# Quantized decoder layer: self-attention, cross-attention and a top-two expert FFN

A Trainium2 kernel in raw Bass, and a series of changes to it. Each change is traced through the code, then its result is given.

The kernel runs a decoder layer batch by batch: each pass of `batch` in `pipeline` walks 25 iterations on PE, ACT, DVE and Pool, interleaving the attention of batch n, the cross-attention of batch n - 1 and the layer norm and QKV projection of batch n + 1. PE fills eight PSUM banks, ACT and DVE drain them, and Pool does affine steps, residual additions and the splitting of expert weights into a high and a low part. The sync queue loads `x_in`, `ctx_in`, the residual and early weight pieces, and stores each finished batch. Semaphores order everything: `filled` and `drained` count bank uses through the class `Uses`, and named semaphores such as `normed`, `affine_done` and `x1_ready` count events per batch. After the batches the tokens are routed, and the expert FFN runs over tiles of 128 slots.

## The inputs

The reference program's inputs, by name, type and shape:

~~~text
x: float32 [8, 224, 512]
ctx_1024: float32 [8, 750, 512]
mask_BxS2_bk0: bool [8, 750]
L0_attn_qkv_w: float32 [768, 512]
L0_attn_qkv_alpha: float32 [768, 1]
L0_attn_bias_q: float32 [1, 16, 1, 1]
L0_attn_bias_k: float32 [1, 16, 1, 1]
L0_attn_q_alpha: float32 [1, 16, 1, 1]
L0_attn_q_zp: float32 [1, 16, 1, 1]
L0_attn_k_alpha: float32 [1, 16, 1, 1]
L0_attn_k_zp: float32 [1, 16, 1, 1]
L0_attn_v_alpha: float32 [1, 16, 1, 1]
L0_attn_v_zp: float32 [1, 16, 1, 1]
L0_attn_attn_alpha: float32 [1, 16, 1, 1]
L0_attn_attn_zp: float32 [1, 16, 1, 1]
L0_attn_proj_w: float32 [512, 256]
L0_attn_proj_b: float32 [512]
L0_attn_proj_alpha: float32 [512, 1]
L0_xattn_Wq: float32 [512, 32]
L0_xattn_bq: float32 [32]
L0_xattn_Wk: float32 [512, 32]
L0_xattn_bk: float32 [32]
L0_xattn_Wv: float32 [512, 32]
L0_xattn_bv: float32 [32]
L0_xattn_Wout: float32 [512, 512]
L0_xattn_bout: float32 [512]
L0_ffn_gamma: float32 [512]
L0_ffn_beta: float32 [512]
L0_ffn_Wr: float32 [512, 8]
L0_ffn_br: float32 [8]
L0_ffn_W1: float32 [8, 512, 2048]
L0_ffn_b1: float32 [8, 2048]
L0_ffn_W2: float32 [8, 2048, 512]
L0_ffn_b2: float32 [8, 512]
~~~

## The kernel

This version passes the check below. Parts that the changes do not touch are left out, as marked.

~~~python
from contextlib import ExitStack
import concourse.bass as bass
from concourse import mybir
F32 = mybir.dt.float32
F16 = mybir.dt.float16
BF16 = mybir.dt.bfloat16
I32 = mybir.dt.int32
U32 = mybir.dt.uint32
U8 = mybir.dt.uint8
ALU = mybir.AluOpType
ACT = mybir.ActivationFunctionType
AX = mybir.AxisListType
EPS_LN = 1e-5
EPS_SIGMA = 1e-8
MAGIC = 12582912.0
Q4 = (-8.0, 7.0)
Q8 = (-128.0, 127.0)
MASKED = -1e-32
class Uses:
    def __init__(self, order):
        self.bank, self.nth, self.per_batch = {}, {}, {}
        for name, bank in order:
            self.bank[name] = bank
            self.nth[name] = self.per_batch.get(bank, 0)
            self.per_batch[bank] = self.nth[name] + 1
    def before(self, name, n):
        return n * self.per_batch[self.bank[name]] + self.nth[name]
    def upto(self, name, n):
        return n * self.per_batch[self.bank[name]] + self.nth[name] + 1
def decoder_layer(nc, A, out, scr):
    BATCH, SEQ, DIM = A["x"].shape
    CTX = A["ctx"].shape[1]
    O3 = A["qkv_w"].shape[0]
    CH = O3 // 3
    HEADS = A["q_alpha"].shape[1]
    HD = CH // HEADS
    PT = SEQ // 2
    TILES = BATCH * 2
    C4 = DIM // 128
    OC = O3 // 128
    XD = A["Wq"].shape[1]
    XREP = DIM // XD
    KC = 6
    KT = CTX // KC
    EXPERTS, _, FF = A["W1"].shape
    SCALE = float(HD) ** -0.5
    INV_SQRT_DIM = float(DIM) ** -0.5
    assert PT == 112 and KT == 125 and DIM == 512 and HD == 16 and XD == 32 and EXPERTS == 8
    SLOT = 128
    PICKS = 2 * BATCH * SEQ
    FFN_TILES = PICKS // SLOT + EXPERTS
    FC = FF // 128
    PIECE = C4 * 128 + DIM
    NSTAGE = 2
    EACH = 2
    ATT = 16
    STEPS = ATT + 8
    SRING, PRING = 2, 3
    CTXT_AT = {0: 0, 1: 1, 4: 2, 8: 3, 10: 4, 11: 5}
    KV_AT = {12: 0, 14: 1}
    KVN_AT, COV_AT = 16, 18
    XT_AT = {2: 0, 3: 1}
    QKV_AT = {5: 0, 6: 1, 7: 2}
    CLIP_AT, VN_AT = 8, 9
    SPLIT_AT = {9: 0, 20: 1}
    EARLY = EACH * (BATCH - 2)
    order = []
    for q in range(STEPS):
        if q < ATT:
            order.append((("s", q), q % SRING))
        if 3 <= q < ATT + 3:
            order.append((("pt", q - 3), 2 + (q - 3) % 2))
        if q in (4, 12):
            order.append((("o", q // 8), 4))
        if q in (13, 21):
            order.append((("oT", q // 8 - 1), 3))
        if q in (14, 22):
            order.append((("pj", q // 8 - 1), 2))
    order += [(u, 5) for u in (("x2T", 0), ("x2T", 1), "q2", "y", "var", "qn", ("st", 0), ("st", 1), ("st", 2), "av",
                               "hT", ("wo", 0), ("wo", 1), ("x4T", 0), ("x4T", 1), "lg")]
    order += [(("ctxT", k), 6) for k in range(KC)] + [(u, 6) for u in (("kv", 0), ("kv", 1), "kvN", "C")]
    order += [(u, 7) for u in (("xT", 0), ("xT", 1), ("qkv", 0), ("qkv", 1), ("qkv", 2), "vN")]
    U = Uses(order)
    with ExitStack() as ctx:
        def sb(name, shape, dt):
            return ctx.enter_context(nc.sbuf_tensor(name, shape, dt))
        def sem(name):
            return ctx.enter_context(nc.semaphore(name))
        B = [ctx.enter_context(nc.psum_tensor(f"bank{i}", [128, 512], F32)) for i in range(8)]
        filled = [sem(f"filled{i}") for i in range(8)]
        drained = [sem(f"drained{i}") for i in range(8)]
        ident = sb("ident", [128, 128], F32)
        ident16 = sb("ident16", [128, 128], F16)
        ones16 = sb("ones16", [128, 128], F16)
        onesf = sb("onesf", [128, 128], F32)
        tri16 = sb("tri16", [128, 128], F16)
        powm = sb("powm", [128, 2], F32)
        nmagic = sb("nmagic", [128, 1], F32)
        powh = sb("powh", [128, 2], F32)
        heads_of = sb("heads_of", [HEADS, 2, 128], F32)
# ... lines 101 to 143 left out
        WORK_WORDS = 9220
        class Region:
            def __init__(self, whole):
                self.whole, self.at = whole, 0
            def take(self, parts, n, dt=F32):
                words = n if dt in (F32, I32, U32) else (n + 1) // 2
                t = self.whole[0:parts, self.at:self.at + words]
                self.at += words
                assert self.at <= self.whole.shape[1], self.at
                return t if dt == F32 else t.bitcast(dt)
        lent = Region(w_exp[:, 1].rearrange("p a f n -> p (a f n)").bitcast(F32))
        ctx_in = lent.take(KT, KC * DIM).rearrange("p (k c) -> p k c", k=KC)
        ctxT = lent.take(128, C4 * CTX).rearrange("p (c k) -> p c k", c=C4)
        x_in = lent.take(PT, 2 * DIM).rearrange("p (j c) -> p j c", j=2)
        xn = lent.take(PT, 2 * DIM).rearrange("p (j c) -> p j c", j=2)
        xh = lent.take(128, C4 * SEQ, F16).rearrange("p (c t) -> p c t", c=C4)
        xl = lent.take(128, C4 * SEQ, F16).rearrange("p (c t) -> p c t", c=C4)
        kvT = lent.take(2 * XD, CTX)
        raw_at, q_at = lent.at, KC * DIM
        uq = lent.take(128, OC * SEQ).rearrange("p (o t) -> p o t", o=OC)
        Pb = lent.take(128, PRING * 2 * SEQ).rearrange("p (r h t) -> p r h t", r=PRING, h=2)
        Eb = lent.take(128, PRING * 2 * SEQ).rearrange("p (r h t) -> p r h t", r=PRING, h=2)
        x2n = lent.take(PT, 2 * DIM).rearrange("p (j c) -> p j c", j=2)
        x2T = lent.take(128, C4 * SEQ).rearrange("p (c t) -> p c t", c=C4)
        o32 = lent.take(PT, CH)
        oT = lent.take(128, CH // 128 * PT).rearrange("p (c t) -> p c t", c=CH // 128)
        work = sb("work", [128, WORK_WORDS], F32)
        own = Region(work[:, :])
# ... lines 172 to 180 left out
        def tokens_last(region):
            return region.take(128, 2 * SEQ, F16).rearrange("p (o t) -> p o t", o=2)
        def tokens_first(region):
            return region.take(PT, 2 * CH, F16).rearrange("p (j c) -> p j c", j=2)
# ... lines 185 to 217 left out
        idxf = own.take(PT, 4).rearrange("p (j e) -> p j e", j=2)
        prep = Region(lent.whole[:, raw_at:])
        qkv_raw = prep.take(128, OC * DIM).rearrange("p (t c) -> p t c", t=OC)
        wout_raw = prep.take(128, XREP * XD // 128 * DIM).rearrange("p (t c) -> p t c", t=DIM // 128)
        proj_raw = prep.take(128, DIM // 128 * CH).rearrange("p (t c) -> p t c", t=DIM // 128)
        prep2 = Region(lent.whole[:, q_at:q_at + C4 * CTX])
        qkv_int = prep2.take(128, OC * DIM, F16).rearrange("p (t c) -> p t c", t=OC)
        proj_int = prep2.take(128, DIM // 128 * CH).rearrange("p (t c) -> p t c", t=DIM // 128)
        ffn = Region(work[:, :])
        xg = ffn.take(128, 2 * DIM, F16)
        xgT = ffn.take(128, 8 * 128, F16).rearrange("p (c t) -> p c t", c=8)
        h32 = ffn.take(128, 2 * 512).rearrange("p (r n) -> p r n", r=2)
        hTh = ffn.take(128, FC * 128, F16).rearrange("p (f t) -> p f t", f=FC)
        hTl = ffn.take(128, FC * 128, F16).rearrange("p (f t) -> p f t", f=FC)
        ysb = ffn.take(128, DIM)
        marks = ffn.take(PT, TILES * EXPERTS, F16)
        cum = [ffn.take(PT, TILES * EXPERTS).rearrange("p (t e) -> p t e", t=TILES) for _ in range(2)]
        cnt = ffn.take(PT, TILES * EXPERTS).rearrange("p (t e) -> p t e", t=TILES)
        slot_of = ffn.take(PT, TILES * EXPERTS).rearrange("p (t e) -> p t e", t=TILES)
        prod = ffn.take(PT, TILES * 2 * EXPERTS).rearrange("p (t k e) -> p t k e", t=TILES, k=2)
        posf = ffn.take(PT, TILES * 2).rearrange("p (t k) -> p t k", t=TILES)
        tot_i = ffn.take(PT, EXPERTS, I32)
        tl = ffn.take(PT, EXPERTS)
        ends = [ffn.take(PT, EXPERTS) for _ in range(2)]
        base = ffn.take(PT, EXPERTS)
        base_row = ffn.take(PT, EXPERTS)
        zsel = ffn.take(EXPERTS, EXPERTS)
        zsum = ffn.take(EXPERTS, 1)
        tile_no = ffn.take(1, FFN_TILES * (EXPERTS - 1)).rearrange("p (t e) -> p t e", e=EXPERTS - 1)
        past = ffn.take(1, FFN_TILES * (EXPERTS - 1)).rearrange("p (t e) -> p t e", e=EXPERTS - 1)
        expert_f = ffn.take(1, FFN_TILES)
        b1raw = ffn.take(128, 128)
        NOUT = 2
        fin = Region(work[:, :])
        y0 = fin.take(PT, NOUT * DIM).rearrange("p (r c) -> p r c", r=NOUT)
        y1 = fin.take(PT, NOUT * DIM).rearrange("p (r c) -> p r c", r=NOUT)
        rs = fin.take(PT, NOUT * DIM).rearrange("p (r c) -> p r c", r=NOUT)
        oo = fin.take(PT, NOUT * DIM).rearrange("p (r c) -> p r c", r=NOUT)
        crow = fin.take(2 * EXPERTS, DIM)
        coefT = stage[0:2 * EXPERTS].rearrange("p s n -> p (s n)")[:, 0:TILES * PT].rearrange("p (t n) -> p t n", t=TILES)
        coef = sb("coef", [PT, TILES, 2 * EXPERTS], F32)
        ssum = sb("ssum", [PT, TILES], F32)
        pos = sb("pos", [PT, TILES, 2], U32)
        zero_at = sb("zero_at", [EXPERTS, 1], U32)
        tile_tab = sb("tile_tab", [1, EXPERTS + 1], I32)
        expert_of = sb("expert_of", [1, FFN_TILES], I32)
        b1T = sb("b1T", [128, EXPERTS * FC], F32)
        xs_back = lent.whole[0:PT, 0:TILES * DIM].bitcast(F16).rearrange("p (t c) -> p t c", t=TILES)
        loaded = sem("loaded")
        consts = sem("consts")
        prep_v = sem("prep_v")
        prep_p = sem("prep_p")
        ctx_loaded = sem("ctx_loaded")
        x_loaded = sem("x_loaded")
        stats = [sem(f"stats{k}") for k in range(4)]
        eps_added = [sem(f"eps_added{k}") for k in range(4)]
        rstd_ready = [sem(f"rstd_ready{k}") for k in range(4)]
        normed = [sem(f"normed{k}") for k in range(4)]
        xpb_ready = sem("xpb_ready")
        xh_ready = sem("xh_ready")
        kvc_ready = sem("kvc_ready")
        qkv_ready = sem("qkv_ready")
        vz_ready = sem("vz_ready")
        nb_ready = sem("nb_ready")
        exp_done = sem("exp_done")
        ra_ready = sem("ra_ready")
        affine_done = sem("affine_done")
        p_ready = sem("p_ready")
        av_done = sem("av_done")
        x1_ready = sem("x1_ready")
        x1b_ready = sem("x1b_ready")
        sg_ready = sem("sg_ready")
        diag_ready = sem("diag_ready")
        res_ready = sem("res_ready")
        xn4_ready = sem("xn4_ready")
        xsh_ready = sem("xsh_ready")
        xs_ready = sem("xs_ready")
        res_stored = sem("res_stored")
        xs_stored = sem("xs_stored")
        mlg_ready = sem("mlg_ready")
        pe_ready = sem("pe_ready")
        picked = sem("picked")
        va = sem("va")
        vb = sem("vb")
        xr_loaded = sem("xr_loaded")
        zero_filled = sem("zero_filled")
        piece_loaded = [sem(f"piece_loaded{k}") for k in range(NSTAGE)]
        high_done = sem("high_done")
        split_done = sem("split_done")
        b1_loaded = sem("b1_loaded")
        marked = sem("marked")
        routed = sem("routed")
        back_loaded = sem("back_loaded")
        scattered = sem("scattered")
        xg_loaded = sem("xg_loaded")
        xT_filled = sem("xT_filled")
        xT_ready = sem("xT_ready")
        h_filled = sem("h_filled")
        relu_done = sem("relu_done")
        hh_ready = sem("hh_ready")
        hs_ready = sem("hs_ready")
        y_filled = sem("y_filled")
        y_drained = sem("y_drained")
        y_stored = sem("y_stored")
        crow_loaded = sem("crow_loaded")
        b2_loaded = sem("b2_loaded")
        coef_filled = sem("coef_filled")
        coefT_ready = sem("coefT_ready")
        res_loaded = [sem(f"res_loaded{r}") for r in range(NOUT)]
        y_gathered = [sem(f"y_gathered{r}") for r in range(NOUT)]
        c_filled = sem("c_filled")
# ... lines 329 to 335 left out
        VA_STEPS, VB_STEPS, VC_STEPS, VX_STEPS = 3, 2 * ATT, 12, 1
        PREP_V = 5
        CONSTS = 24
# ... lines 339 to 350 left out
        def load_piece(sp, e, f, k):
            sp.dma_start(stage[:, k, 0:C4 * 128].rearrange("p (e f c m) -> p e f c m", e=1, f=1, c=C4),
                         w1_all[:, bass.ds(e, 1), bass.ds(f, 1)]).then_inc(piece_loaded[k], 16)
            sp.dma_start(stage[:, k, C4 * 128:PIECE].unsqueeze(1).unsqueeze(1),
                         w2_all[:, bass.ds(e, 1), bass.ds(f, 1)]).then_inc(piece_loaded[k], 16)
        def row(name):
            v = A[name]
            return v.rearrange("c u -> u c") if len(v.shape) == 2 else v.rearrange("(u c) -> u c", u=1)
        def col(name):
            return A[name].rearrange("(c u) -> c u", u=1)
        def over(v, parts):
            return v.to_broadcast([parts, v.shape[1]])
        def wait_apart(eng, *waits):
            waits = [(s, eng.to_reg(value)) for s, value in waits]
            eng.wait_ge(loaded, LOADED)
            for s, value in waits:
                eng.wait_ge(s, value)
# ... lines 368 to 393 left out
        LOADED = 16 * len(loads)
        def splits(n):
            return not isinstance(n, int) or n < BATCH - 2
        def pipeline(eng, early, late, context, cross, project):
            def batch(n, b, first=False, last=False):
                for q in range(STEPS + 1):
                    if q < STEPS:
                        early(q, n, b)
                    if q > 0:
                        context(q - 1, n, b)
                        if not first:
                            cross(q - 1, n - 1, 1 - b)
                        if not last:
                            project(q - 1, n + 1, 1 - b)
                    if q < STEPS:
                        late(q, n, b)
            for q in range(STEPS):
                project(q, 0, 0)
            batch(0, 0, first=True)
            with eng.Fori(0, (BATCH - 2) // 2) as m:
                batch(2 * m + 1, 1)
                batch(2 * m + 2, 0)
            batch(BATCH - 1, 1, last=True)
            for q in range(STEPS):
                cross(q, BATCH - 1, 1)
        @block.sync
        def _(sp):
            for k, (dst, src) in enumerate(loads):
                with nc.allow_non_contiguous_dma(reason="small parameter vectors"):
                    sp.dma_start(dst, src).then_inc(loaded, 16)
            def load_x(n):
                sp.dma_start(x_in.unsqueeze(1), x_rows[:, bass.ds(n, 1)]).then_inc(x_loaded, 16)
            def load_ctx(n):
                sp.dma_start(ctx_in.unsqueeze(1), ctx_rows[:, bass.ds(n, 1)]).then_inc(ctx_loaded, 16)
            def load_residual(n):
                sp.dma_start(xpb.unsqueeze(1), x_rows[:, bass.ds(n, 1)]).then_inc(xr_loaded, 16)
            def store_batch(n, b):
                sp.wait_ge(res_ready, n + 1)
                sp.dma_start(res_rows[:, bass.ds(n, 1)], x1s[b].unsqueeze(1)).then_inc(res_stored, 16)
                sp.wait_ge(xs_ready, n + 1)
                sp.dma_start(xs_rows[:, bass.ds(n, 1)], xs.unsqueeze(1)).then_inc(xs_stored, 16)
            def load_early(i):
                for k in range(EACH):
                    sp.wait_ge(split_done, i)
                    load_piece(sp, 0, i + k, k)
            def batch(n, b, more_x=True, more=True, before=True):
                if more_x:
                    sp.wait_ge(normed[0], n + 2)
                    load_x(n + 2)
                if before and more:
                    load_early(EACH * (n - 1))
                if more:
                    last = ("ctxT", KC - 1)
                    sp.wait_ge(filled[U.bank[last]], U.upto(last, n))
                    load_ctx(n + 1)
                if before:
                    store_batch(n - 1, 1 - b)
                if more:
                    sp.wait_ge(x1_ready, 2 * (n + 1))
                    load_residual(n + 1)
            load_x(0)
            load_ctx(0)
            load_residual(0)
            sp.wait_ge(consts, CONSTS)
            sp.dma_start(xg_all, zeros16.unsqueeze(1).to_broadcast([SLOT, FFN_TILES + 2, 2 * DIM])).then_inc(zero_filled, 16)
            sp.wait_ge(normed[0], 1)
            load_x(1)
            batch(0, 0, before=False)
            with sp.Fori(0, (BATCH - 4) // 2) as m:
                batch(2 * m + 1, 1)
                batch(2 * m + 2, 0)
            batch(BATCH - 3, 1)
            batch(BATCH - 2, 0, more_x=False)
            batch(BATCH - 1, 1, more_x=False, more=False)
            store_batch(BATCH - 1, 1)
            for i in range(EARLY, FC, EACH):
                load_early(i)
            sp.wait_ge(res_stored, 16 * BATCH)
            sp.wait_ge(xs_stored, 16 * BATCH)
            sp.wait_ge(picked, BATCH)
            sp.dma_start(xs_back, xs_all).then_inc(back_loaded, 16)
            sp.dma_start(b1raw, A["b1"].rearrange("e (f p) -> (e f) p", p=128)).then_inc(b1_loaded, 16)
            with sp.Fori(1, EXPERTS) as e:
                with sp.Fori(0, FC // NSTAGE) as i:
                    for k in range(NSTAGE):
                        sp.wait_ge(split_done, e * FC + i * NSTAGE + k - (NSTAGE - 1))
                        load_piece(sp, e, i * NSTAGE + k, k)
            sp.wait_ge(y_stored, 16 * FFN_TILES)
            sp.dma_start(crow[EXPERTS:2 * EXPERTS, :], A["b2"]).then_inc(b2_loaded, 16)
            with sp.Fori(0, TILES // NOUT) as i:
                for r in range(NOUT):
                    sp.wait_ge(c_drained, NOUT * i)
# ... lines 486 to 492 left out
        def _(pool):
# ... lines 494 to 502 left out
            g.memset(powh[:, :], 0.5).then_inc(consts, 1)
            g.memset(kneg[:, :], 0.0).then_inc(consts, 1)
            g.memset(kvN[:, :, 2 * XD:2 * XD + 1], 1.0).then_inc(consts, 1)
            g.iota(iota8[:, :], pattern=[[1, EXPERTS]], base=0, channel_multiplier=0,
                   allow_small_or_imprecise_dtypes=True).then_inc(consts, 1)
            g.iota(parity_i[:, :], pattern=[[1, 1]], base=0, channel_multiplier=1).then_inc(consts, 1)
            pool.wait_ge(consts, 13)
            g.memset(kneg[0:XD, :], -1.0 / CTX).then_inc(consts, 1)
            g.affine_select(out=ident[:, :], in_=ident[:, :], compare_op=ALU.not_equal, fill=1.0, base=0,
                            pattern=[[-1, 128]], channel_multiplier=1).then_inc(consts, 1)
            g.affine_select(out=tri16[:, :], in_=tri16[:, :], compare_op=ALU.is_ge, fill=0.0, base=-1,
                            pattern=[[1, 128]], channel_multiplier=-1).then_inc(consts, 1)
            g.affine_select(out=heads_of[:, :, :], in_=heads_of[:, :, :], compare_op=ALU.is_ge, fill=0.0,
                            base=0, pattern=[[128, 2], [1, 128]], channel_multiplier=-HD).then_inc(consts, 1)
            pool.wait_ge(consts, 17)
            g.affine_select(out=heads_of[:, :, :], in_=heads_of[:, :, :], compare_op=ALU.is_ge, fill=0.0,
                            base=HD - 1, pattern=[[-128, 2], [-1, 128]], channel_multiplier=HD).then_inc(consts, 1)
            for a in range(128 // XD):
                g.affine_select(out=sel32[:, :], in_=sel32[:, :], compare_op=ALU.not_equal, fill=1.0,
                                base=-XD * a, pattern=[[-1, XD]], channel_multiplier=1).then_inc(consts, 1)
                pool.wait_ge(consts, 19 + a)
            g.tensor_copy(ident16[:, :], ident[:, :]).then_inc(consts, 1)
            g.memset(zeros16, 0.0).then_inc(consts, 1)
            pool.wait_ge(loaded, LOADED)
            def rstd_of(k, n):
                wait_apart(pool, (stats[k], n + 1))
                g.tensor_scalar(ve[:, k], mv[:, k, :, 1], EPS_LN, None, ALU.add).then_inc(eps_added[k], 1)
                pool.wait_ge(eps_added[k], n + 1)
                g.tensor_tensor(rstd[:, k], ve[:, k], powm[0:PT, :], ALU.pow).then_inc(rstd_ready[k], 1)
            def split_piece(w, f, i):
                k = f % NSTAGE
                wait_apart(pool, (piece_loaded[k], 32 * i + 32))
                g.tensor_scalar(w[:, 0, f, :], stage[:, k, :], 1.0, 0.0, ALU.mult, ALU.add).then_inc(high_done, 1)
                pool.wait_ge(high_done, NSTAGE * i + k + 1)
                g.tensor_tensor(w[:, 1, f, :], stage[:, k, :], w[:, 0, f, :], ALU.subtract).then_inc(split_done, 1)
            def project(q, n, b):
                if q == 0:
                    rstd_of(0, n)
            def context(q, n, b):
                pass
            def early(q, n, b):
                if q == 1:
                    pool.wait_ge(xr_loaded, 16 * (n + 1))
                    for j in range(2):
                        last = g.tensor_tensor(xpb[:, j], xpb[:, j], projb[:, :], ALU.add)
                    last.then_inc(xpb_ready, 1)
                if q in (15, 23):
                    if q == 15:
                        pool.wait_ge(xpb_ready, n + 1)
                    u = ("pj", q // 8 - 1)
                    pool.wait_ge(drained[U.bank[u]], U.upto(u, n))
                    j = q // 8 - 1
                    g.tensor_tensor(x1s[b][:, j], x1s[b][:, j], xpb[:, j], ALU.add).then_inc(x1_ready, 1)
            def late(q, n, b):
                q -= 1
                if 0 <= q < ATT:
                    if q >= PRING:
                        u = ("pt", q - PRING)
                        pool.wait_ge(filled[U.bank[u]], U.upto(u, n))
                    wait_apart(pool, (ra_ready, n * ATT + q + 1))
                    for h in range(2):
                        H = 2 * (q % 8) + h
                        last = g.tensor_scalar(Pb[0:PT, q % PRING, h], Eb[0:PT, q % PRING, h],
                                               ra[:, q, h:h + 1], zH[:, H:H + 1], ALU.mult, ALU.add)
                    last.then_inc(affine_done, 1)
            def cross(q, n, b):
                if q == 0:
                    rstd_of(1, n)
                if q == 1:
                    pool.wait_ge(x1_ready, 2 * (n + 1))
                    for j in range(2):
                        last = g.tensor_tensor(x2[:, j], x1s[b][:, j], boutb[:, :], ALU.add)
                    last.then_inc(x1b_ready, 1)
# ... lines 576 to 602 left out
            def split_expert(e, place, first):
                if not first:
                    done = pool.value_load(tile_tab[0:1, bass.ds(e - 1, 1)], min_val=0, max_val=FFN_TILES)
                    wait_apart(pool, (y_filled, done))
                for f in range(FC):
                    split_piece(w_exp[:, place], f, e * (FC // NSTAGE) + f // NSTAGE)
# ... lines 609 to 623 left out
        def _(act):
# ... lines 625 to 627 left out
            def open_(u, n):
                act.wait_ge(filled[U.bank[u]], U.upto(u, n))
                return B[U.bank[u]]
            def copy_out(u, n, dst, src):
                act.wait_ge(filled[U.bank[u]], U.upto(u, n))
                s.activation(dst, src, ACT.Copy).then_inc(drained[U.bank[u]], 1)
            def project(q, n, b):
                if q in XT_AT:
                    j = XT_AT[q]
                    bank = open_(("xT", j), n)
                    s.activation(xh[:, :, j * PT:(j + 1) * PT], bank[:, 0:4 * PT].rearrange("p (c t) -> p c t", c=C4),
                                 ACT.Copy).then_inc(xh_ready, 1)
                if q in QKV_AT:
                    p = QKV_AT[q]
                    bank = open_(("qkv", p), n)
                    for o in (2 * p, 2 * p + 1):
                        last = s.activation(uq[:, o], bank[:, o % 2 * SEQ:(o % 2 + 1) * SEQ], ACT.Identity,
                                            bias=biasB[:, o:o + 1], scale=scaleA[:, o:o + 1])
                    last.then_inc(drained[7], 1)
                if q == VN_AT:
                    copy_out("vN", n, vNs[b], B[7][0:PT, 0:CH].bitcast(F16).rearrange("p (j c) -> p j c", j=2))
            def context(q, n, b):
                if q in CTXT_AT and CTXT_AT[q] % 2 == 0:
                    k = CTXT_AT[q]
                    copy_out(("ctxT", k), n, ctxT[:, :, k * KT:(k + 1) * KT],
                             B[6][:, 0:4 * KT].rearrange("p (c t) -> p c t", c=C4))
                if q in KV_AT:
                    h = KV_AT[q]
                    bank = open_(("kv", h), n)
                    s.activation(kvT[:, h * CTX // 2:(h + 1) * CTX // 2], bank[0:2 * XD, 0:CTX // 2], ACT.Identity,
                                 bias=bkv[:, 0:1], accum_out=ksum[:, h:h + 1]).then_inc(drained[6], 1)
                if q == KVN_AT:
                    copy_out("kvN", n, kvN[:, :, 0:2 * XD], B[6][0:KT, 0:KC * 2 * XD].rearrange("p (k d) -> p k d", k=KC))
# ... lines 661 to 670 left out
            def late(q, n, b):
                if q < ATT:
# ... lines 673 to 677 left out
                    for h in range(2):
                        H = 2 * (q % 8) + h
# ... lines 680 to 722 left out
            def load_xg(i):
                act.dma_start(xg.unsqueeze(1), xg_all[:, bass.ds(i, 1)]).then_inc(xg_loaded, 16)
# ... lines 725 to 747 left out
        def _(pe):
            t = nc.tensor
            def close(mm, u):
                mm.then_inc(filled[U.bank[u]], 1)
            def open_(u, n):
                pe.wait_ge(drained[U.bank[u]], U.before(u, n))
                return B[U.bank[u]]
# ... lines 755 to 776 left out
            def project(q, n, b):
                if q in XT_AT:
                    j = XT_AT[q]
                    if j == 0:
                        pe.wait_ge(normed[0], n + 1)
                    bank = open_(("xT", j), n)
                    for c in range(C4):
                        last = t.transpose(bank[:, c * PT:(c + 1) * PT], xn[:, j, c * 128:(c + 1) * 128], ident[0:PT, 0:PT])
                    close(last, ("xT", j))
                if q in QKV_AT:
                    p = QKV_AT[q]
                    bank = open_(("qkv", p), n)
                    for o in (2 * p, 2 * p + 1):
                        for c in range(C4):
                            for part in (xh, xl):
                                last = t.matmul(bank[:, o % 2 * SEQ:(o % 2 + 1) * SEQ], wT[:, c, o * 128:(o + 1) * 128],
                                                part[:, c], start=(c == 0 and part is xh), stop=(c == C4 - 1 and part is xl))
                    close(last, ("qkv", p))
                if q == VN_AT:
                    pe.wait_ge(qkv_ready, n + 1)
                    bank = open_("vN", n)
                    for j in range(2):
                        for o in range(2):
                            last = t.transpose(bank[0:PT, :].bitcast(F16)[:, j * CH + o * 128:j * CH + (o + 1) * 128],
                                               vTs[b][:, o, j * PT:(j + 1) * PT], ident16[:, :])
                    close(last, "vN")
            def context(q, n, b):
                if q in CTXT_AT:
                    k = CTXT_AT[q]
                    if k == 0:
                        pe.wait_ge(ctx_loaded, 16 * (n + 1))
                    bank = open_(("ctxT", k), n)
                    for c in range(C4):
                        last = t.transpose(bank[:, c * KT:(c + 1) * KT], ctx_in[:, k, c * 128:(c + 1) * 128],
                                           ident[0:KT, 0:KT])
                    close(last, ("ctxT", k))
                if q in KV_AT:
                    h = KV_AT[q]
                    bank = open_(("kv", h), n)
                    for c in range(C4):
                        last = t.matmul(bank[0:2 * XD, 0:CTX // 2], wkv[:, c, :],
                                        ctxT[:, c, h * CTX // 2:(h + 1) * CTX // 2], start=(c == 0), stop=(c == C4 - 1))
                    close(last, ("kv", h))
                if q == KVN_AT:
                    wait_apart(pe, (drained[6], U.before("kvN", n)), (kvc_ready, n + 1))
                    for k in range(KC):
                        last = t.transpose(B[6][0:KT, k * 2 * XD:(k + 1) * 2 * XD], kvT[:, k * KT:(k + 1) * KT],
                                           ident[0:2 * XD, 0:2 * XD])
                    close(last, "kvN")
                if q == COV_AT:
                    bank = open_("C", n)
                    for k in range(KC):
                        last = t.matmul(bank[0:XD, 0:XD], kvN[:, k, 0:XD], kvN[:, k, 0:XD], start=(k == 0), stop=(k == KC - 1))
                    close(last, "C")
            def early(q, n, b):
                pass
            def late(q, n, b):
# ... lines 834 to 851 left out
                if 4 <= q < ATT + 4:
# ... lines 853 to 859 left out
                    for h in range(2):
                        H = 2 * (r % 8) + h
# ... lines 862 to 886 left out
            def cross(q, n, b):
                if q in (2, 3):
                    j = q - 2
                    if j == 0:
                        pe.wait_ge(normed[1], n + 1)
                    bank = open_(("x2T", j), n)
                    for c in range(C4):
# ... lines 894 to 963 left out
            def transpose_xg(i):
                pe.wait_ge(xg_loaded, 16 * (i + 1))
                pe.wait_ge(xT_ready, i)
                for c in range(8):
                    last = t.transpose(B[4][:, :].bitcast(F16)[:, c * 128:(c + 1) * 128], xg[:, c * 128:(c + 1) * 128], ident16[:, :])
                last.then_inc(xT_filled, 1)
# ... lines 970 to 1005 left out
        def _(dve):
            v = nc.vector
            class Chain:
                def __init__(self, s, n, per_batch):
                    self.s, self.base, self.k = s, n * per_batch, 0
                def __call__(self, ins, plain=False):
                    self.k += 1
                    ins.then_inc(self.s, 1)
                    if plain:
                        wait_apart(dve, (self.s, self.base + self.k))
                    else:
                        dve.wait_ge(self.s, self.base + self.k)
            prep = sem("prep_chain")
            chained = [0]
            def link(ins):
                chained[0] += 1
                ins.then_inc(prep, 1)
                dve.wait_ge(prep, chained[0])
            dve.wait_ge(loaded, LOADED)
            dve.wait_ge(consts, CONSTS)
# ... lines 1026 to 1051 left out
            link(v.tensor_scalar(parity_i[:, :], parity_i[:, :], 4, 1, ALU.logical_shift_right, ALU.bitwise_and))
            link(v.tensor_copy(parity[:, 1:2], parity_i[:, :]))
            link(v.tensor_scalar(parity[:, 0:1], parity[:, 1:2], -1.0, 1.0, ALU.mult, ALU.add))
            link(v.tensor_tensor(cH[:, :], rowp[:, 3], rowp[:, 4], ALU.mult))
            link(v.tensor_scalar(cH[:, :], cH[:, :], SCALE, None, ALU.mult))
            link(v.tensor_scalar(ncH[:, :], cH[:, :], -1.0, None, ALU.mult))
            link(v.tensor_scalar(zH[:, :], rowp[:, 1], MAGIC, None, ALU.add))
            link(v.tensor_scalar(nzH[:, :], zH[:, :], -1.0, MAGIC, ALU.mult, ALU.add))
            link(v.tensor_tensor(oscale[:, :], rowp[:, 0], rowp[:, 2], ALU.mult))
            dve.wait_ge(prep_p, 3)
            link(v.tensor_scalar(mbias[:, :], B[1][0:KT, 0:BATCH * KC], MASKED, None, ALU.mult))
            link(v.tensor_copy(woutS[:, :], B[2][0:XD, :]))
            dve.wait_ge(prep_p, 4)
            for c in range(C4):
                link(v.tensor_copy(wT[:, c], B[3 + c][:, :].bitcast(F16)[:, 0:O3]))
            dve.wait_ge(prep_p, 5)
            link(v.tensor_copy(wpT[:, 0], B[7][:, :]))
            v.tensor_copy(wpT[:, 1], B[0][:, :]).then_inc(prep_v, 1)
            def stats_of(k, n, link, src):
                for j in range(2):
                    last = v.bn_stats(st6[:, k, j], src[:, j])
                link(last, plain=True)
                for j in range(2):
                    last = v.bn_aggr(mv[:, k, j], st6[:, k, j])
                last.then_inc(stats[k], 1)
            def norm(k, n, dst, src):
                dve.wait_ge(rstd_ready[k], n + 1)
                for j in range(2):
                    last = v.tensor_scalar(dst[:, j], src[:, j], mv[:, k, j, 0:1], rstd[:, k, j:j + 1],
                                           ALU.subtract, ALU.mult)
                last.then_inc(normed[k], 1)
            def open_(u, n):
                dve.wait_ge(filled[U.bank[u]], U.upto(u, n))
                return B[U.bank[u]]
            chains = {}
            def project(q, n, b):
                if q == 0:
                    chains["va"] = Chain(va, n, VA_STEPS)
                    dve.wait_ge(x_loaded, 16 * (n + 1))
                    stats_of(0, n, chains["va"], x_in)
                link = chains["va"]
                if q == 1:
                    norm(0, n, xn, x_in)
                if q in XT_AT:
                    j = XT_AT[q]
                    dve.wait_ge(xh_ready, 2 * n + j + 1)
                    t = slice(j * PT, (j + 1) * PT)
                    v.tensor_tensor(xl[:, :, t], B[7][:, 0:4 * PT].rearrange("p (c t) -> p c t", c=C4), xh[:, :, t],
                                    ALU.subtract).then_inc(drained[7], 1)
                if q == CLIP_AT:
                    dve.wait_ge(drained[7], U.upto(("qkv", 2), n))
                    link(v.tensor_scalar(uq, uq, Q4[0], Q4[1], ALU.max, ALU.min))
                    link(v.tensor_scalar(uq, uq, MAGIC, -MAGIC, ALU.add, ALU.add))
                    for o in range(2):
                        for e, dst in enumerate((qes[b], qos[b])):
                            v.tensor_scalar(dst[:, o], uq[:, o], zpc[:, o:o + 1], parity[:, e:e + 1], ALU.subtract, ALU.mult)
                        v.tensor_scalar(kTs[b][:, o], uq[:, 2 + o], zpc[:, 2 + o:3 + o], None, ALU.subtract)
                        last = v.tensor_scalar(vTs[b][:, o], uq[:, 4 + o], zpc[:, 4 + o:5 + o], None, ALU.subtract)
                    last.then_inc(qkv_ready, 1)
                if q == VN_AT + 1:
                    dve.wait_ge(drained[7], U.upto("vN", n))
                    for j in range(2):
                        last = v.tensor_tensor(vzs[b][:, j].rearrange("p (h d) -> p h d", d=HD),
                                               vNs[b][:, j].rearrange("p (h d) -> p h d", d=HD),
                                               nzH[:, :].unsqueeze(2).to_broadcast([PT, HEADS, HD]), ALU.mult)
                    last.then_inc(vz_ready, 1)
                    assert link.k == VA_STEPS, link.k
            def context(q, n, b):
                if q in CTXT_AT and CTXT_AT[q] % 2 == 1:
                    k = CTXT_AT[q]
                    bank = open_(("ctxT", k), n)
                    v.tensor_copy(ctxT[:, :, k * KT:(k + 1) * KT],
                                  bank[:, 0:4 * KT].rearrange("p (c t) -> p c t", c=C4)).then_inc(drained[6], 1)
                if q == KVN_AT - 1:
                    dve.wait_ge(drained[6], U.upto(("kv", 1), n))
                    Chain(vx, n, VX_STEPS)(v.scalar_tensor_tensor(kshift, ksum[:, 0:1], ksum[:, 1:2], kneg[:, :], ALU.add, ALU.mult))
                    v.tensor_scalar(kvT, kvT, kshift[:, 0:1], None, ALU.add).then_inc(kvc_ready, 1)
                if q == COV_AT:
                    v.tensor_copy(covC, open_("C", n)[0:XD, 0:XD]).then_inc(drained[6], 1)
            def early(q, n, b):
                if q == 0:
                    chains["vb"] = Chain(vb, n, VB_STEPS)
                if 4 <= q < ATT + 4 and q % 2 == 1:
                    u = ("pt", q - 4)
# ... lines 1136 to 1140 left out
                if 2 <= q < ATT + 2:
                    dve.wait_ge(affine_done, n * ATT + q - 2 + 1)
                    P = Pb[0:PT, (q - 2) % PRING]
# ... lines 1144 to 1156 left out
            def late(q, n, b):
                link = chains["vb"]
                if 1 <= q < ATT + 1:
                    H = slice(2 * ((q - 1) % 8), 2 * ((q - 1) % 8) + 2)
# ... lines 1161 to 1164 left out
                if q < ATT:
                    bank = open_(("s", q), n)
                    H = slice(2 * (q % 8), 2 * (q % 8) + 2)
# ... lines 1168 to 1171 left out
            def cross(q, n, b):
                if q == 0:
                    chains["vc"] = Chain(vc, n, VC_STEPS)
                    dve.wait_ge(x1_ready, 2 * (n + 1))
                    stats_of(1, n, chains["vc"], x1s[b])
                link = chains["vc"]
                if q == 1:
                    norm(1, n, x2n, x1s[b])
# ... lines 1180 to 1212 left out
                if q == 17:
                    norm(2, n, x2n, x2)
                    dve.wait_ge(normed[2], n + 1)
                    stats_of(3, n, link, x2n)
                    for j in range(2):
                        last = v.tensor_tensor(x1s[b][:, j], x2[:, j], x2n[:, j], ALU.add)
                    last.then_inc(res_ready, 1)
                if q == 18:
                    norm(3, n, x2n, x2n)
                    dve.wait_ge(normed[3], n + 1)
                    for j in range(2):
                        last = v.tensor_tensor(x2n[:, j], x2n[:, j], gammab[:, :], ALU.mult)
# ... lines 1225 to 1262 left out
            def link(ins, plain=False):
                routing[0] += 1
                ins.then_inc(route, 1)
                if plain:
                    wait_apart(dve, (route, routing[0]))
                else:
                    dve.wait_ge(route, routing[0])
# ... lines 1270 to 1321 left out
            def drain_xT(i):
                dve.wait_ge(xT_filled, i + 1)
                v.tensor_copy(xgT, B[4][:, :].bitcast(F16).rearrange("p (c t) -> p c t", c=8)).then_inc(xT_ready, 1)
# ... lines 1325 to 1348 left out
_INS = {
# ... lines 1350 to 1360 left out
def kernel(**inputs):
# ... lines 1362 to 1367 left out
    for short, name in _INS.items():
        a = _np.ascontiguousarray(inputs[name])
        arrays[f"in_{short}_dram"] = a
        args[short] = nc.dram_tensor(f"in_{short}_dram", a.shape, _mybir.dt.from_np(a.dtype), kind="ExternalInput").ap()
# ... lines 1372 to 1380 left out
    scr = {k: nc.dram_tensor(f"scr_{k}", shape, dt, kind="Internal").ap() for k, (shape, dt) in scratch.items()}
    out = nc.dram_tensor("out_0_dram", (tokens, dim), _mybir.dt.float32, kind="ExternalOutput").ap()
# ... lines 1383 to 1386 left out
~~~

## The check

Each version is built for the chip and then run in the instruction-level simulator with its race detector on. The run must end, and the outputs must be finite and agree with the reference within bounds. A version can fail by a data race (a PSUM bank conflict among them), a semaphore race, a deadlock, NaN or inf, wrong values, a read of memory that it has not written, or a refusal by the build. The simulator fills memory that was never written with NaN and refuses most reads of bytes that still belong to an earlier tile.

## Change 1, to the kernel above

~~~diff
--- before.py
+++ after.py
@@ -59,9 +59,10 @@
     CTXT_AT = {0: 0, 1: 1, 4: 2, 8: 3, 10: 4, 11: 5}
     KV_AT = {12: 0, 14: 1}
     KVN_AT, COV_AT = 16, 18
-    XT_AT = {2: 0, 3: 1}
-    QKV_AT = {5: 0, 6: 1, 7: 2}
-    CLIP_AT, VN_AT = 8, 9
+    LN_AT = 13
+    XT_AT = {15: 0, 16: 1}
+    QKV_AT = {17: 0, 19: 1, 20: 2}
+    CLIP_AT, VN_AT = 21, 22
     SPLIT_AT = {9: 0, 20: 1}
     EARLY = EACH * (BATCH - 2)
     order = []
@@ -437,15 +438,15 @@
                     sp.wait_ge(split_done, i)
                     load_piece(sp, 0, i + k, k)
             def batch(n, b, more_x=True, more=True, before=True):
-                if more_x:
-                    sp.wait_ge(normed[0], n + 2)
-                    load_x(n + 2)
                 if before and more:
                     load_early(EACH * (n - 1))
                 if more:
                     last = ("ctxT", KC - 1)
                     sp.wait_ge(filled[U.bank[last]], U.upto(last, n))
                     load_ctx(n + 1)
+                if more_x:
+                    sp.wait_ge(normed[0], n + 2)
+                    load_x(n + 2)
                 if before:
                     store_batch(n - 1, 1 - b)
                 if more:
@@ -536,7 +537,7 @@
                 pool.wait_ge(high_done, NSTAGE * i + k + 1)
                 g.tensor_tensor(w[:, 1, f, :], stage[:, k, :], w[:, 0, f, :], ALU.subtract).then_inc(split_done, 1)
             def project(q, n, b):
-                if q == 0:
+                if q == LN_AT:
                     rstd_of(0, n)
             def context(q, n, b):
                 pass
@@ -1085,12 +1086,12 @@
                 return B[U.bank[u]]
             chains = {}
             def project(q, n, b):
-                if q == 0:
+                if q == LN_AT:
                     chains["va"] = Chain(va, n, VA_STEPS)
                     dve.wait_ge(x_loaded, 16 * (n + 1))
                     stats_of(0, n, chains["va"], x_in)
-                link = chains["va"]
-                if q == 1:
+                link = chains.get("va")
+                if q == LN_AT + 1:
                     norm(0, n, xn, x_in)
                 if q in XT_AT:
                     j = XT_AT[q]
~~~

The next batch's layer norm and QKV projection move from steps 0 to 10 to steps 13 to 23, and sync puts `load_early` and `load_ctx` ahead of `load_x`. Two things are to be checked: whether each wait in sync's new order is met by work that needs no later DMA of that queue, and whether `project` issues every step through `VN_AT + 1` before the next batch reads its results.

In batch n sync first waits for `split_done` at 2(n - 1), which counts pieces of earlier batches. The queue's previous entry, `load_residual(n)`, waited for `x1_ready` at 2n. Pool gives that at step 23 of batch n - 1, behind the splits that `SPLIT_AT` sets at 9 and 20. The next wait, `filled[6]` at 10n + 6, is met by PE's step 11, and `normed[0]` at n + 2 by DVE's step 14. The split at step 9 precedes both, and its piece is already issued. The rows of batch n + 1 and the context of batch n were loaded in sync's batch n - 1, so none of these waits needs a later entry. `store_batch(n - 1)` waits for `res_ready`, which comes at DVE's step 17, later than step 14, and `load_residual` stays last.

`batch` runs `for q in range(STEPS + 1)` with `STEPS` 24 and calls `project(q - 1, n + 1, 1 - b)`, which covers steps 0 to 23; `VN_AT + 1` is 23. Bank 7's uses at 15, 16, 17, 19, 20 and 22 keep the sequence of `order`. The `va` chain links once at 13 and twice at 21, equal to `VA_STEPS`. Every engine has issued the whole projection when its next batch starts.

Verdict: it passes the check.

Result: the version passed the check.

## Change 2, on top of change 1

~~~diff
--- before.py
+++ after.py
@@ -264,6 +264,7 @@
         expert_of = sb("expert_of", [1, FFN_TILES], I32)
         b1T = sb("b1T", [128, EXPERTS * FC], F32)
         xs_back = lent.whole[0:PT, 0:TILES * DIM].bitcast(F16).rearrange("p (t c) -> p t c", t=TILES)
+        print("left", nc.sbuf_bytes_remaining, own.at, ffn.at, fin.at, lent.at, raw_at, q_at, prep.at)
         loaded = sem("loaded")
         consts = sem("consts")
         prep_v = sem("prep_v")
@@ -1086,7 +1087,7 @@
                 return B[U.bank[u]]
             chains = {}
             def project(q, n, b):
-                if q == LN_AT:
+                if q == 0:
                     chains["va"] = Chain(va, n, VA_STEPS)
                     dve.wait_ge(x_loaded, 16 * (n + 1))
                     stats_of(0, n, chains["va"], x_in)
~~~

DVE's `stats_of(0, ...)` and its `va` chain return to step 0, while `rstd_of` and `norm` stay at `LN_AT` and `LN_AT + 1`, and a build-time `print` is added. Two things are to be checked: whether sync can issue the `load_x` that step 0 awaits without needing later DVE work, and whether `x_in` and `mv[:, 0]` stay unchanged from step 0 until `norm` reads them.

`project(0, n + 1, ...)` runs in batch n and waits for `x_loaded` at 16(n + 2), the completion of `load_x(n + 1)`. Sync issues that load in its batch n - 1, after `filled[6]` at 10(n - 1) + 6 and `normed[0]` at n + 1. DVE's `norm(0, n, xn, x_in)` gives the latter at step 14 of batch n - 1 and reads from `x_in` only the rows of batch n. For batch 0, `load_x(1)` stands ahead of the batches and waits for `normed[0]` at 1, which the prologue's `project` supplies. `filled[6]` needs PE's step 11 of batch n - 1, and the entries ahead of it wait for batch n - 1 or earlier. Each load awaited at step 0 therefore rests on no DVE work that is still to come.

`load_x(n + 2)`, which overwrites `x_in`, waits for `normed[0]` at n + 2, and the last instruction of `norm` for batch n + 1 makes that increment. The rows therefore stay from step 0 through step 14. `stats_of` writes `mv[:, k]` with k = 0 here, and `rstd_of` awaits `stats[0]` at one increment per batch. Both operands are intact when read.

Verdict: it passes the check.

Result: the version passed the check.

## Change 3, on top of change 1

~~~diff
--- before.py
+++ after.py
@@ -264,6 +264,7 @@
         expert_of = sb("expert_of", [1, FFN_TILES], I32)
         b1T = sb("b1T", [128, EXPERTS * FC], F32)
         xs_back = lent.whole[0:PT, 0:TILES * DIM].bitcast(F16).rearrange("p (t c) -> p t c", t=TILES)
+        print("left", nc.sbuf_bytes_remaining, own.at, ffn.at, fin.at, lent.at, raw_at, q_at, prep.at)
         loaded = sem("loaded")
         consts = sem("consts")
         prep_v = sem("prep_v")
@@ -438,15 +439,15 @@
                     sp.wait_ge(split_done, i)
                     load_piece(sp, 0, i + k, k)
             def batch(n, b, more_x=True, more=True, before=True):
+                if more_x:
+                    sp.wait_ge(normed[0], n + 2)
+                    load_x(n + 2)
                 if before and more:
                     load_early(EACH * (n - 1))
                 if more:
                     last = ("ctxT", KC - 1)
                     sp.wait_ge(filled[U.bank[last]], U.upto(last, n))
                     load_ctx(n + 1)
-                if more_x:
-                    sp.wait_ge(normed[0], n + 2)
-                    load_x(n + 2)
                 if before:
                     store_batch(n - 1, 1 - b)
                 if more:
~~~

Sync's wait on `normed[0]` and its `load_x(n + 2)` go back ahead of `load_early` and `load_ctx`, with the projection left at its late steps, and a build-time `print` is added. Two things are to be checked: whether `normed[0]` can reach `n + 2` without the pieces that `load_early` then loads, and whether `load_ctx(n + 1)` still follows the last read of `ctx_in`.

For n = 1 sync waits for `normed[0]` at 3, and `load_early(0)` stands behind that wait. The third increment is DVE's `norm` at step `LN_AT + 1`, 14, of `project`, issued at q = 15. Before it DVE runs `early(11)`, where `dve.wait_ge(affine_done, n * ATT + q - 2 + 1)` asks for 26. Batch 0 gave 16 and Pool's `late(1)` to `late(9)` give nine; `late(10)` makes the 26th. `batch` issues step 9 of the other parts before `late(10)`, and `SPLIT_AT = {9: 0, 20: 1}` sets the first split there. A split needs `piece_loaded[0]` at 32, and `load_early(0)` is the first entry to raise it.

`load_ctx(n + 1)` still waits for `filled[6]` at 10n + 6, the sixth `ctxT` transpose group. The Trainium skill's page "TensorE: Matmul & The Clock Gate" says matmuls complete in program order, so `ctx_in` has been read.

The circle closes at the first place: sync holds the piece with `normed[0]` at 2 of 3, DVE holds the norm with `affine_done` at 25 of 26, and Pool's `late(10)` stays behind a split that lacks the piece. Batch 1 never finishes.

Verdict: it deadlocks.

Result: the version deadlocked.

~~~text
DeadlockException: Deadlock detected!
simulate(): machine quiescent with 19 timeline(s) still parked — deadlock:
  Core 0: SP waits for DVE, DVE waits for PL, PL waits for ACT, ACT waits for SP.
  The program has branches, so an instruction said to be still to come may never run.
  Core 0: SP is stuck at I-8657 (FusedRegOps, just before kernel.py:427): normed0 (Sem134) is 2 and must be >= 3. DVE I-7213 (TensorScalarPtr, kernel.py:1082) would add 1, but comes 60 instructions after I-7090, where DVE is stuck; 1 more instruction would add to it.
  Core 0: DVE is stuck at I-7090 (TensorScalarPtr, kernel.py:1146): affine_done (Sem146) is 25 and must be >= 26. PL I-580 (TensorScalarPtr, kernel.py:567) adds 1 on each pass of its loop, and PL is stuck in that loop at I-8689; 47 more instructions would add to it.
  Core 0: PL
~~~
